# A change to a kernel

A Trainium2 kernel in raw Bass for eight cores. Each change is traced through the code before it is run; then its result is given, and at the end why.

## The reference

~~~python
import numpy as np
import jax
import jax.numpy as jnp
def _softmax(x, axis=-1):
    return jax.nn.softmax(x, axis=axis)
def _gelu(x):
    return jax.nn.gelu(x, approximate=True)
def _silu(x):
    return jax.nn.silu(x)
def _sigmoid(x):
    return jax.nn.sigmoid(x)
def _layernorm(x, axis=-1, eps=1e-5):
    m = jnp.mean(x, axis=axis, keepdims=True)
    v = jnp.var(x, axis=axis, keepdims=True)
    return (x - m) / jnp.sqrt(v + eps)
def _scatter_add(tgt, idx, src, axis=0):
    return tgt.at[idx].add(src)
def _segment_sum(src, seg, n):
    return jax.ops.segment_sum(src, seg, n)
kernel_name = 'mk_macaron_d1_jaxref_1024_ad44dd'
def setup_inputs(seed: int = 0):
    np.random.seed(seed)
    _w = jnp.asarray
    def _L0_attn_setup():
        import jax, jax.numpy as jnp
        import numpy as np
        EMBED_DIM = 1024
        NUM_HEADS = 16
        D_K = EMBED_DIM // NUM_HEADS
        MAX_LEN = 1024
        BATCH = 4
        SEQ = 1024
        key = jax.random.key(seed)
        ks = jax.random.split(key, 6)
        s = 1.0 / np.sqrt(EMBED_DIM)
        return {'x': jax.random.normal(ks[0], (BATCH, SEQ, EMBED_DIM), jnp.float32), 'Wq': jax.random.normal(ks[1], (EMBED_DIM, EMBED_DIM), jnp.float32) * s, 'bq': jnp.zeros((EMBED_DIM,), jnp.float32), 'Wk': jax.random.normal(ks[2], (EMBED_DIM, EMBED_DIM), jnp.float32) * s, 'bk': jnp.zeros((EMBED_DIM,), jnp.float32), 'Wv': jax.random.normal(ks[3], (EMBED_DIM, EMBED_DIM), jnp.float32) * s, 'bv': jnp.zeros((EMBED_DIM,), jnp.float32), 'Wo': jax.random.normal(ks[4], (EMBED_DIM, EMBED_DIM), jnp.float32) * s, 'bo': jnp.zeros((EMBED_DIM,), jnp.float32), 'rel_table': jax.random.normal(ks[5], (2 * MAX_LEN - 1, D_K), jnp.float32)}
    _L0_attn_in = _L0_attn_setup()
    def _L0_ffn_setup():
        import jax, jax.numpy as jnp
        import numpy as np
        DM = 1024
        NEXPERTS = 32
        EXPERTSETS = 4
        EXPERTSIZE = 32
        BATCH, SEQ = (4, 2048)
        key = jax.random.key(seed)
        k0, k1, k2, k3 = jax.random.split(key, 4)
        scale = 0.02
        x = jax.random.normal(k0, (BATCH, SEQ, DM), jnp.float32)
        controller = jax.random.normal(k1, (DM, NEXPERTS, EXPERTSETS), jnp.float32) * scale
        f1 = jax.random.normal(k2, (DM, NEXPERTS, EXPERTSETS, EXPERTSIZE), jnp.float32) * scale
        bias = jnp.zeros((NEXPERTS, EXPERTSETS, EXPERTSIZE), jnp.float32)
        f2 = jax.random.normal(k3, (NEXPERTS, EXPERTSETS, EXPERTSIZE, DM), jnp.float32) * scale
        return {'x': x, 'controller': controller, 'f1': f1, 'bias': bias, 'f2': f2}
    _L0_ffn_in = _L0_ffn_setup()
    _d = {
        "L0_attn_x": _L0_attn_in["x"],
        "L0_attn_Wq": _L0_attn_in["Wq"],
        "L0_attn_bq": _L0_attn_in["bq"],
        "L0_attn_Wk": _L0_attn_in["Wk"],
        "L0_attn_bk": _L0_attn_in["bk"],
        "L0_attn_Wv": _L0_attn_in["Wv"],
        "L0_attn_bv": _L0_attn_in["bv"],
        "L0_attn_Wo": _L0_attn_in["Wo"],
        "L0_attn_bo": _L0_attn_in["bo"],
        "L0_attn_rel_table": _L0_attn_in["rel_table"],
        "L0_ffn_controller": _L0_ffn_in["controller"],
        "L0_ffn_f1": _L0_ffn_in["f1"],
        "L0_ffn_bias": _L0_ffn_in["bias"],
        "L0_ffn_f2": _L0_ffn_in["f2"],
    }
    _x0 = _d["L0_attn_x"]
    _d["L0_attn_x"] = jax.random.normal(jax.random.fold_in(jax.random.key(seed), 1), (8, 2048, 1024), dtype=_x0.dtype)
    del _x0
    return _d
def reference(L0_attn_x, L0_attn_Wq, L0_attn_bq, L0_attn_Wk, L0_attn_bk, L0_attn_Wv, L0_attn_bv, L0_attn_Wo, L0_attn_bo, L0_attn_rel_table, L0_ffn_controller, L0_ffn_f1, L0_ffn_bias, L0_ffn_f2):
    def _L0_attn_ref(x, Wq, bq, Wk, bk, Wv, bv, Wo, bo, rel_table):
        import jax, jax.numpy as jnp
        import numpy as np
        EMBED_DIM = 1024
        NUM_HEADS = 16
        D_K = EMBED_DIM // NUM_HEADS
        MAX_LEN = 1024
        BATCH = 4
        SEQ = 1024
        b, n, e = x.shape
        h, d = (NUM_HEADS, D_K)
        def proj(W, bias):
            y = jnp.einsum('bne,fe->bnf', x, W) + bias
            return y.reshape(b, n, h, d).transpose(0, 2, 1, 3)
        Q = proj(Wq, bq)
        K = proj(Wk, bk)
        V = proj(Wv, bv)
        scores_content = jnp.einsum('bhid,bhjd->bhij', Q, K)
        pos = jnp.arange(n)
        rel_pos = jnp.clip(pos[:, None] - pos[None, :] + MAX_LEN - 1, 0, 2 * MAX_LEN - 2)
        rel_emb = rel_table[rel_pos]
        scores_pos = jnp.einsum('bhid,ijd->bhij', Q, rel_emb)
        scores = (scores_content + scores_pos) / np.sqrt(d).astype(np.float32)
        attn = jax.nn.softmax(scores, axis=-1)
        out = jnp.einsum('bhij,bhjd->bhid', attn, V)
        out = out.transpose(0, 2, 1, 3).reshape(b, n, e)
        return jnp.einsum('bne,fe->bnf', out, Wo) + bo
    def _L0_ffn_ref(x, controller, f1, bias, f2):
        import jax, jax.numpy as jnp
        import numpy as np
        DM = 1024
        NEXPERTS = 32
        EXPERTSETS = 4
        EXPERTSIZE = 32
        BATCH, SEQ = (4, 2048)
        B, L, d = x.shape
        t = controller.shape[1]
        g = L // t
        grouped = x.reshape(B, g, t, d)
        logits = jnp.einsum('bgtd,des->bgtes', grouped, controller)
        tie = jnp.linspace(0.0, 1e-06, t, dtype=logits.dtype).reshape(t, 1, 1)
        logits = logits + tie
        perm = (logits == jnp.max(logits, axis=-3, keepdims=True)).astype(x.dtype)
        perm = jax.lax.stop_gradient(perm)
        dispatched = jnp.einsum('bgtd,bgtes->bgesd', grouped, perm)
        inner = jax.nn.relu(jnp.einsum('bgesd,desf->bgesf', dispatched, f1) + bias)
        intermediate = jnp.einsum('bgesf,esfd->bgesd', inner, f2)
        out = jnp.einsum('bgesd,bgtes->bgtd', intermediate, perm)
        return out.reshape(B, L, d)
    x = L0_attn_x
    x = x + 0.5 * _L0_ffn_ref(_layernorm(x, axis=-1), L0_ffn_controller, L0_ffn_f1, L0_ffn_bias, L0_ffn_f2)
    x = x + _L0_attn_ref(_layernorm(x, axis=-1), L0_attn_Wq, L0_attn_bq, L0_attn_Wk, L0_attn_bk, L0_attn_Wv, L0_attn_bv, L0_attn_Wo, L0_attn_bo, L0_attn_rel_table)
    x = x + 0.5 * _L0_ffn_ref(_layernorm(x, axis=-1), L0_ffn_controller, L0_ffn_f1, L0_ffn_bias, L0_ffn_f2)
    return x
~~~

## The kernel

This version passes the check below. Parts that the changes do not touch are left out, as marked.

~~~python
import numpy as np
from contextlib import ExitStack
import concourse.bass as bass
import concourse.mybir as mybir
from concourse.bass_utils import run_bass_kernel_spmd
from concourse.ap import AP
F32 = mybir.dt.float32
AF = mybir.ActivationFunctionType
ALU = mybir.AluOpType
AX = mybir.AxisListType
S = 2048
DM = 1024
NPAIR = 8
NT = 16
NES = 128
TG = 32
FF = 32
NG = 64
QW = 2175
SCRW = 52736
class Bld:
    ENGS = ("sync", "gpsimd", "tensor", "vector", "scalar")
# ... lines 23 to 27 left out
        self.cnt = {}
    def sem(self, name):
        self.sems[name] = self.stack.enter_context(self.nc.semaphore(name))
        self.cnt[name] = 0
    def wait(self, eng, semname, val):
        if val is None or val <= 0:
            return
        s = self.sems[semname]
        self.th[eng].append(lambda e, s=s, v=val: e.wait_ge(s, v))
    def op(self, eng, fn, inc=None, n=1):
        if inc is None:
            self.th[eng].append(fn)
            return None
        self.cnt[inc] += n
        s = self.sems[inc]
        self.th[eng].append(lambda e, fn=fn, s=s, n=n: fn(e).then_inc(s, n))
        return self.cnt[inc]
    def dma(self, eng, out, in_, inc):
        return self.op(eng, lambda e, o=out, i=in_: e.dma_start(out=o, in_=i),
                       inc=inc, n=16)
def build_nc():
    nc = bass.Bass("TRN2", target_bir_lowering=False)
    x = nc.dram_tensor("x", [S, DM], F32, kind="ExternalInput").ap()
    wqt = nc.dram_tensor("wqt", [DM, DM], F32, kind="ExternalInput").ap()
    wkt = nc.dram_tensor("wkt", [DM, DM], F32, kind="ExternalInput").ap()
    wvt = nc.dram_tensor("wvt", [DM, DM], F32, kind="ExternalInput").ap()
    wot = nc.dram_tensor("wot", [DM, DM], F32, kind="ExternalInput").ap()
    bqs = nc.dram_tensor("bqs", [128, 8], F32, kind="ExternalInput").ap()
    bks = nc.dram_tensor("bks", [128, 8], F32, kind="ExternalInput").ap()
    bvrep = nc.dram_tensor("bvrep", [128, DM], F32, kind="ExternalInput").ap()
    borep = nc.dram_tensor("borep", [128, DM], F32, kind="ExternalInput").ap()
    gttd = nc.dram_tensor("gttd", [128, 2047], F32, kind="ExternalInput").ap()
    ctrlc = nc.dram_tensor("ctrlc", [128, 1024], F32, kind="ExternalInput").ap()
    f1p = nc.dram_tensor("f1p", [NES * FF, DM], F32, kind="ExternalInput").ap()
    f1bs = nc.dram_tensor("f1bs", [128, 32], F32, kind="ExternalInput").ap()
    f2r = nc.dram_tensor("f2r", [NES * FF, DM], F32, kind="ExternalInput").ap()
    identh = nc.dram_tensor("identh", [128, 128], F32, kind="ExternalInput").ap()
    maskh = nc.dram_tensor("maskh", [128, 128], F32, kind="ExternalInput").ap()
    tie4h = nc.dram_tensor("tie4h", [128, 128], F32, kind="ExternalInput").ap()
    out = nc.dram_tensor("out", [S, DM], F32, kind="ExternalOutput").ap()
    xs1 = nc.dram_tensor("xs1", [S, DM], F32).ap()
    xs2 = nc.dram_tensor("xs2", [S, DM], F32).ap()
    aofm = nc.dram_tensor("aofm", [DM, S], F32).ap()
    qsl = nc.dram_tensor("qsl", [3 * 256, QW], F32).ap()
    itb = nc.dram_tensor("itb", [NES * NG, DM], F32).ap()
    with ExitStack() as stack:
        SCR = stack.enter_context(nc.sbuf_tensor("SCR", [128, SCRW], F32))
        IDENT = stack.enter_context(nc.sbuf_tensor("IDENT", [128, 128], F32))
        TIE4 = stack.enter_context(nc.sbuf_tensor("TIE4", [128, 128], F32))
        EPS = stack.enter_context(nc.sbuf_tensor("EPS", [128, 1], F32))
        PS = stack.enter_context(nc.psum_tensor("PS", [128, 4096], F32))
        P1 = PS[:, 2560:3584]
        b = Bld(nc, stack)
        DMA_SEMS = ("ld", "sx", "so", "sp", "fba", "fbb", "fbc",
                    "fbd", "qwa", "qwb", "qwc", "gra", "grb", "grc",
                    "iwa", "iwb", "iwc", "xta", "xtb",
                    "aow", "aox", "yxa", "yxb", "yxc", "yxd",
                    "ysa", "ysb", "ysc", "ysd", "lxa", "lxb", "lxc", "lxd",
                    "rga", "rgb", "rgc", "rgd", "rha", "rhb", "rhc", "rhd",
                    "wka", "wva", "wqa")
        for s_ in DMA_SEMS + ("gm", "pe", "ac", "ve"):
            b.sem(s_)
        def barrier(eng):
            for s_ in DMA_SEMS + ("gm", "pe", "ac", "ve"):
                b.wait(eng, s_, b.cnt[s_])
        def scr(lo, hi, p0=0, p1=128):
            return SCR[p0:p1, lo:hi]
        BVR = 5120
        BQ = 7168
        BK = 7176
        STT = 7184
        XA = 7296
        HBASE = XA + 16384
        TAIL = HBASE + 16384
# ... lines 102 to 107 left out
        consts_gp = b.cnt["gm"]
        def ap(off, dims, p0=0, np_=128):
            return AP(SCR[:, :].tensor, p0 * SCRW + off, [[SCRW, np_]] + dims)
        def pap(off, dims, p0=0, np_=128):
            return AP(PS[:, :].tensor, PS[:, :].offset + p0 * 4096 + off,
                      [[4096, np_]] + dims)
        def wt(eng, *toks):
            for t in toks:
                if t is not None:
                    b.wait(eng, t[0], t[1])
        SEM = {"tensor": "pe", "scalar": "ac", "vector": "ve", "gpsimd": "gm"}
        def do(eng, fn, sig=True):
            if not sig:
                b.op(eng, fn)
                return None
            return (SEM[eng], b.op(eng, fn, inc=SEM[eng]))
        def dma(eng, out, in_, sem):
            return (sem, b.dma(eng, out, in_, sem))
        def mm(out, lhsT, rhs, start, stop, sig=False, tr=False):
            if tr:
                return do("tensor", lambda e: e.matmul(
                    out, lhsT, rhs, start=start, stop=stop,
                    is_transpose=True), sig)
            return do("tensor", lambda e: e.matmul(
                out, lhsT, rhs, start=start, stop=stop), sig)
        def emit_ln(src_hbm):
            for eng in Bld.ENGS:
                barrier(eng)
            SMALL = STT + 80
            LXS = ("lxa", "lxb", "lxc", "lxd")
            lx_ld = []
            for ch in range(4):
                src_ap = AP(src_hbm.tensor, src_hbm.offset + 512 * DM * ch,
                            [[DM, 128], [128 * DM, 4], [1, DM]])
                lx_ld.append(b.dma("sync",
                                   AP(SCR[:, :].tensor, XA + 4096 * ch,
                                      [[SCRW, 128], [DM, 4], [1, DM]]),
                                   src_ap, LXS[ch]))
            vsum = 0
            for ch in range(4):
                b.wait("vector", LXS[ch], lx_ld[ch])
                vsum = b.op("vector",
                            lambda e, ch=ch: e.reduce_sum(
                                scr(STT + 4 * ch, STT + 4 * ch + 4),
                                AP(SCR[:, :].tensor, XA + 4096 * ch,
                                   [[SCRW, 128], [DM, 4], [1, DM]]),
                                axis=AX.X),
                            inc="ve")
            for t in range(NT):
                b.wait("scalar", LXS[t // 4], lx_ld[t // 4])
                b.op("scalar",
                     lambda e, t=t: e.activation(
                         SCR[:, HBASE + 1024 * t:HBASE + 1024 * (t + 1)],
                         scr(XA + 1024 * t, XA + 1024 * (t + 1)),
                         AF.Square, accum_out=scr(STT + 16 + t, STT + 17 + t)),
                     inc="ac")
            acs = b.cnt["ac"]
            b.wait("vector", "ve", vsum)
            vmean = b.op("vector",
                         lambda e: e.tensor_scalar(
                             scr(STT + 32, STT + 48), scr(STT, STT + 16),
                             1.0 / DM, None, ALU.mult),
                         inc="ve")
            b.wait("vector", "ve", vmean)
            vmsq = b.op("vector",
                        lambda e: e.tensor_tensor(
                            scr(SMALL, SMALL + 16), scr(STT + 32, STT + 48),
                            scr(STT + 32, STT + 48), ALU.mult),
                        inc="ve")
            b.wait("vector", "ac", acs)
            b.wait("vector", "ve", vmsq)
            vvar = b.op("vector",
                        lambda e: e.scalar_tensor_tensor(
                            scr(STT + 48, STT + 64), scr(STT + 16, STT + 32),
                            1.0 / DM, scr(SMALL, SMALL + 16),
                            ALU.mult, ALU.subtract),
                        inc="ve")
            b.wait("scalar", "ve", vvar)
            b.wait("scalar", "gm", consts_gp)
            a1 = b.op("scalar",
                      lambda e: e.activation(scr(SMALL, SMALL + 16),
                                             scr(STT + 48, STT + 64),
                                             AF.Ln, bias=EPS[:, 0:1], scale=1.0),
                      inc="ac")
            b.wait("scalar", "ac", a1)
            a2 = b.op("scalar",
                      lambda e: e.activation(scr(STT + 64, STT + 80),
                                             scr(SMALL, SMALL + 16),
                                             AF.Exp, scale=-0.5),
                      inc="ac")
            b.wait("vector", "ac", a2)
            for t in range(NT):
                ht = b.op("vector",
                          lambda e, t=t: e.tensor_scalar(
                              scr(XA + 1024 * t, XA + 1024 * (t + 1)),
                              scr(XA + 1024 * t, XA + 1024 * (t + 1)),
                              scr(STT + 32 + t, STT + 33 + t),
                              scr(STT + 64 + t, STT + 65 + t),
                              ALU.subtract, ALU.mult),
                          inc="ve")
                b.wait("tensor", "ve", ht)
                b.wait("tensor", "ve", b.cnt["ve"])
                for m in range(8):
                    b.op("tensor",
                         lambda e, t=t, m=m: e.matmul(
                             P1[:, 128 * m:128 * (m + 1)],
                             scr(XA + 1024 * t + 128 * m,
                                 XA + 1024 * t + 128 * (m + 1)),
                             IDENT[:, :], start=True, stop=True,
                             is_transpose=True),
                         inc="pe")
                pev = b.cnt["pe"]
                b.wait("vector", "pe", pev)
                b.op("vector",
                     lambda e, t=t: e.tensor_copy(
                         AP(SCR[:, :].tensor, HBASE + 128 * t,
                            [[SCRW, 128], [2048, 8], [1, 128]]),
                         P1[:, 0:1024]),
                     inc="ve")
            return b.cnt["ve"]
        def emit_ffn(src_hbm, dst_hbm):
            PT, PRM, LG, BDM, BD, RM = 0, 2048, 4096, 4096, 4608, 4864
            D, H = XA, HBASE
            W1 = [TAIL + 2048 * i for i in range(4)]
            W2 = [TAIL + 2048 * i + 1024 for i in range(4)]
            ITS = (5120, TAIL + 8192, TAIL + 10240)
            CT, HFM = 5120, TAIL + 8192
            FB, MASK = TAIL + 12288, TAIL + 12320
            SUM, SQ, MEAN, VAR, RSTD, SMALL = (STT, STT + 16, STT + 32,
                                               STT + 48, STT + 64, STT + 80)
            for eng in Bld.ENGS:
                barrier(eng)
            ct_ld = dma("sync", ap(CT, [[1, 1024]]), ctrlc[:, :], "ld")
            LXS = ("lxa", "lxb", "lxc", "lxd")
            x_ld = []
# ... lines 243 to 249 left out
            WSEM = ("fba", "fbb", "fbc", "fbd")
# ... lines 251 to 265 left out
            nsing, sing_free = [0], [(), ()]
            def next_pair():
                k = npair[0] % 3
                npair[0] += 1
                return k
            def next_single():
                k = nsing[0] % 2
                nsing[0] += 1
                return k
# ... lines 275 to 287 left out
            def emit_h(ch):
                def st(base):
                    return scr(base + 4 * ch, base + 4 * ch + 4)
                wt("vector", sum_t[ch])
# ... lines 292 to 421 left out
            ITSEM = ("iwa", "iwb", "iwc")
# ... lines 423 to 456 left out
            def emit_f2(c):
                its = ITS[c % 3]
                wt("tensor", bd_t[c][1], bd_t[c][3])
                evs = []
                for nb in range(2):
                    k = next_pair()
                    wt("tensor", pair_free[k])
                    for half in range(2):
                        tok = mm(PS[:, 1024 * k + 512 * half:
                                    1024 * k + 512 * (half + 1)],
                                 ap(BD + 128 * (c % 2), [[1, 128]],
                                    64 * half, 64),
                                 ap(W2[c % 4] + 512 * nb, [[1, 512]],
                                    64 * half, 64),
                                 True, True, sig=(half == 1))
                    eng = "vector" if nb == 0 else "scalar"
                    wt(eng, tok, it_st.get(c - 3))
                    dst = ap(its + 512 * nb, [[1024, 2], [1, 512]])
                    src = PS[:, 1024 * k:1024 * (k + 1)]
                    if nb == 0:
                        ev = do("vector", lambda e, dst=dst, src=src:
                                e.tensor_copy(dst, src))
                    else:
                        ev = do("scalar", lambda e, dst=dst, src=src:
                                e.activation(dst, src, AF.Copy, scale=1.0))
                    pair_free[k] = ev
                    evs.append(ev)
                bd_free[c] = tok
                w_rd[c] = tok
                load_weights(c + 4)
                wt("gpsimd", *evs)
                it_st[c] = dma(
                    "gpsimd",
                    AP(itb.tensor, 4 * c * NG * DM,
                       [[DM, 128], [128 * DM, 2], [1, DM]]),
                    ap(its, [[1024, 2], [1, 1024]]), ITSEM[c % 3])
            for eg in range(4):
                emit_bdm(eg, 0)
                emit_bdm(eg, 1)
                for t in range(NT):
                    if t + 2 < NT:
                        emit_bdm(eg, t + 2)
                    emit_dispatch(eg, t)
# ... lines 500 to 507 left out
            IT = [D + 4096 * i for i in range(4)] + [H + 4096 * i
                                                     for i in range(4)]
            ISEM = ("rga", "rgb", "rgc", "rgd", "rha", "rhb", "rhc", "rhd")
            XT = [TAIL + 1024 * i for i in range(4)]
            XSEM = ("yxa", "yxb", "yxc", "yxd")
            SSEM = ("ysa", "ysb", "ysc", "ysd")
            last_pe = w_rd[31]
            wt("sync", last_pe, it_st[29], it_st[30], it_st[31])
            wt("gpsimd", last_pe)
            i_ld, x2_ld, c_t, s_t = {}, {}, {}, {}
            def load_it(t):
                if t >= NT:
                    return
                wt("sync", c_t.get(t - 8))
                i_ld[t] = dma("sync", ap(IT[t % 8], [[1, 4096]]),
                              AP(itb.tensor, 4 * t * DM,
                                 [[NG * DM, 128], [1, 4096]]), ISEM[t % 8])
            def load_x(t):
                if t >= NT:
                    return
                wt("gpsimd", s_t.get(t - 4))
                x2_ld[t] = dma("gpsimd", ap(XT[t % 4], [[1, 1024]]),
                               src_hbm[128 * t:128 * (t + 1), :], XSEM[t % 4])
            for t in range(7):
                load_it(t)
            for t in range(3):
                load_x(t)
            for t in range(NT):
                load_it(t + 7)
                load_x(t + 3)
                k = next_pair()
                wt("tensor", i_ld[t], pair_free[k])
                for nb in range(2):
                    for a in range(4):
                        tok = mm(pap(1024 * k + 512 * nb, [[1, 512]],
                                     32 * a, 32),
                                 ap(PRM + 128 * t + 32 * a, [[1, 32]]),
                                 ap(IT[t % 8] + 1024 * a + 512 * nb,
                                    [[1, 512]]),
                                 True, True, sig=(nb == 1 and a == 3))
                c_t[t] = tok
                wt("vector", tok, x2_ld[t])
                xo = ap(XT[t % 4], [[1, 1024]])
                y = do("vector", lambda e, xo=xo, k=k: e.scalar_tensor_tensor(
                    xo, PS[:, 1024 * k:1024 * (k + 1)], 0.5, xo,
                    ALU.mult, ALU.add))
                pair_free[k] = y
                wt("gpsimd", y)
                s_t[t] = dma("gpsimd", dst_hbm[128 * t:128 * (t + 1), :],
                             ap(XT[t % 4], [[1, 1024]]), SSEM[t % 4])
        def emit_attn(src_hbm, dst_hbm, hfm_ve):
            NEG = -3.0e38
            GT, AOT, BO2 = 0, 2048, 0
            PT = (3072, 4096)
            WQ, WK, WV = 6144, 46208, 47232
            SR = (XA, XA + 4096, XA + 8192)
            QT = XA + 12288
            KT = (TAIL + 2048, XA + 14336)
            VT = (TAIL + 4096, TAIL)
            QS = (TAIL + 8192, TAIL + 9472, TAIL + 10752)
            WO = TAIL + 2048
            AOF = HBASE
            XT = SR[2]
            MX, NM, ZZ, BQS = STT, STT + 16, STT + 32, STT + 48
            RZ, RB = TAIL + 12032, TAIL + 12160
            NIT = 16 * NPAIR
            BK_Q, BK_C, BK_T, BK_PV, BK_PJ = 0, 1024, 2048, 3072, 3584
            before = [(s_, b.cnt[s_]) for s_ in ("pe", "ac", "ve", "gm")]
            wt("tensor", ("ve", hfm_ve))
            wt("scalar", ("ve", hfm_ve), ("pe", b.cnt["pe"]))
            wt("vector", ("pe", b.cnt["pe"]))
            wt("gpsimd", *before)
            wt("sync", *before)
            def load_w(src, off, p, sem):
                return dma("sync", ap(off, [[128, 8], [1, 128]]),
                           AP(src.tensor, 128 * p,
                              [[DM, 128], [128 * DM, 8], [1, 128]]), sem)
            w_k = load_w(wkt, WK, 0, "wka")
            w_v = load_w(wvt, WV, 0, "wva")
            w_q = load_w(wqt, WQ, 0, "wqa")
            bv_ld = dma("sync", ap(BVR, [[1, 1024]]), bvrep[:, :], "sx")
            gt_ld = dma("sync", ap(GT, [[1, 2047]]), gttd[:, :], "ld")
            wt("vector", bv_ld)
            bq_tok = do("vector", lambda e: e.tensor_scalar(
                scr(BQS, BQS + 8), scr(BQ, BQ + 8), 0.125, None, ALU.mult))
            wt("scalar", bq_tok)
            state = {"pj": None, "q": [None] * 4, "k": [None, None],
                     "v": [None, None], "wk": w_k, "wv": w_v, "wq": w_q}
            def proj_qk_piece(p, dst, woff, bof, scale, wtok, nb, part):
                if part == 0:
                    wt("tensor", wtok, state["pj"])
                tok = None
                for m in (2 * part, 2 * part + 1):
                    tok = mm(PS[:, BK_PJ:BK_PJ + 512],
                             ap(woff + 128 * m, [[1, 128]]),
                             ap(HBASE + 2048 * m + 512 * nb, [[1, 512]]),
                             m == 0, m == 7, sig=(m == 7))
                if part < 3:
                    return None
                wt("scalar", tok)
                state["pj"] = do("scalar", lambda e: e.activation(
                    ap(dst + 512 * nb, [[1, 512]]), PS[:, BK_PJ:BK_PJ + 512],
                    AF.Identity, bias=scr(bof + p, bof + p + 1), scale=scale))
                return tok
            def proj_v_piece(p, c):
                wt("tensor", state["wv"] if c == 0 else None, state["pj"])
                tok = None
                for m in range(8):
                    tok = mm(PS[:, BK_PJ:BK_PJ + 128],
                             ap(HBASE + 2048 * m + 128 * c, [[1, 128]]),
                             ap(WV + 128 * m, [[1, 128]]),
                             m == 0, m == 7, sig=(m == 7))
                wt("vector", tok)
                state["pj"] = do("vector", lambda e: e.tensor_tensor(
                    ap(VT[p % 2] + 128 * c, [[1, 128]]),
                    PS[:, BK_PJ:BK_PJ + 128],
                    ap(BVR + 128 * p, [[1, 128]]), ALU.add))
                return tok
            def pieces_k(p):
                for nb in range(4):
                    for part in range(4):
                        def piece(nb=nb, part=part):
                            tok = proj_qk_piece(p, KT[p % 2], WK, BK, 1.0,
                                                state["wk"], nb, part)
                            if tok:
                                state["k"][p % 2] = state["pj"]
                            if tok and nb == 3 and p + 1 < NPAIR:
                                wt("sync", tok)
                                state["wk"] = load_w(wkt, WK, p + 1, "wka")
                        yield piece
            def pieces_v(p):
                for c in range(NT):
                    def piece(c=c):
                        tok = proj_v_piece(p, c)
                        state["v"][p % 2] = state["pj"]
                        if c == NT - 1 and p + 1 < NPAIR:
                            wt("sync", tok)
                            state["wv"] = load_w(wvt, WV, p + 1, "wva")
                    yield piece
            def pieces_q(p, nbs):
                for nb in nbs:
                    for part in range(4):
                        def piece(nb=nb, part=part):
                            tok = proj_qk_piece(p, QT, WQ, BQS, 0.125, state["wq"],
                                                nb, part)
                            if tok:
                                state["q"][nb] = state["pj"]
                            if tok and nb == 3 and p + 1 < NPAIR:
                                wt("sync", tok)
                                state["wq"] = load_w(wqt, WQ, p + 1, "wqa")
                        yield piece
            def window(q):
                if q <= 7:
                    return 0, 1151 + 128 * q, 896 - 128 * q
                return 128 * q - 896, 3071 - 128 * q, 0
# ... lines 663 to 683 left out
            QSSEM = ("qwa", "qwb", "qwc")
            def emit_qr(n, ci):
                p, q = n // 16, n % 16
                ch = qr_chunks(q)
                if ci >= len(ch):
                    return lambda: None
                o, wd, g, special = ch[ci]
                wt("tensor", state["q"][q // 4], qr_free[0], gt_ld)
                tok = None
                for h in range(2):
                    tok = mm(pap(BK_Q + 512 * h, [[1, wd]]),
                             ap(QT + 128 * q, [[1, 128]], 64 * h, 64),
                             ap(GT + g, [[1, wd]], 64 * h, 64),
                             True, True, sig=(h == 1))
                def evict():
                    slot = nqs[0] % 3
                    nqs[0] += 1
                    fill_first = special and q >= 8
                    base = QS[slot] + (128 if fill_first else 0)
                    wt("scalar", tok, qs_free[slot])
                    ev = do("scalar", lambda e: e.activation(
                        ap(base, [[640, 2], [1, wd]]),
                        pap(BK_Q, [[512, 2], [1, wd]]), AF.Copy, scale=1.0))
                    if special:
                        col = 0 if fill_first else wd - 1
                        fo = QS[slot] if fill_first else QS[slot] + wd
                        ev = do("scalar", lambda e: e.activation(
                            ap(fo, [[640, 2], [1, 128]]),
                            pap(BK_Q + col, [[512, 2], [0, 128]]),
                            AF.Copy, scale=1.0))
                    qr_free[0] = ev
                    od, wdd = o, wd
                    if special:
                        wdd = wd + 128
                        od = o - 128 if fill_first else o
                    wt("sync", ev)
                    if n >= 3 and ci == 0:
                        wt("sync", rd_tok[n - 3])
                    qs_free[slot] = dma(
                        "sync",
                        AP(qsl.tensor, (n % 3) * 256 * QW + od,
                           [[QW, 128], [128 * QW, 2], [1, wdd]]),
                        ap(QS[slot], [[640, 2], [1, wdd]]), QSSEM[slot])
                    wr_tok.setdefault(n, []).append(qs_free[slot])
                return evict
            def band(q):
                lo = max(0, 128 * (q - 8))
                hi = min(S, 128 * (q + 9))
                return lo, hi
            RDSEM = ("gra", "grb", "grc")
# ... lines 734 to 747 left out
            def sr(n, off, dims, h=None):
                if h is None:
                    return ap(SR[n % 3] + off, [[2048, 2]] + dims)
                return ap(SR[n % 3] + 2048 * h + off, dims)
# ... lines 752 to 819 left out
            def emit_rz(n):
                wt("tensor", z_tok[n], pv_free[0], rz_tok[0])
                tok = mm(PS[:, BK_PV + 128:BK_PV + 256], ap(RB, [[1, 128]]),
                         IDENT[:, :], True, True, sig=True, tr=True)
                rz_ps[0] = tok
            def evict_rz():
                wt("scalar", rz_ps[0], pv_free[0])
                rz_tok[0] = do("scalar", lambda e: e.activation(
                    ap(RZ, [[1, 128]]), PS[:, BK_PV + 128:BK_PV + 256],
                    AF.Copy, scale=1.0))
# ... lines 830 to 864 left out
            def emit_pv(n, g):
# ... lines 866 to 880 left out
                if g == 3:
# ... lines 882 to 886 left out
                    pv_free[0] = do("vector", lambda e: e.tensor_tensor(
                        ap(AOT + 512 * slot + 128 * (q % 4), [[1, 128]]),
                        PS[:, BK_PV:BK_PV + 128],
                        ap(RZ, [[1, 128]]), ALU.mult))
                    if q % 4 == 3:
                        wt("gpsimd", pv_free[0])
                        ao_tok[slot] = dma(
                            "gpsimd",
                            AP(aofm.tensor, 128 * p * S + 512 * (q // 4),
                               [[S, 128], [1, 512]]),
                            ap(AOT + 512 * slot, [[1, 512]]),
                            "aow" if slot == 0 else "aox")
                        last_ao[0] = ao_tok[slot]
            for piece in [*pieces_k(0), *pieces_q(0, range(4)), *pieces_v(0)]:
                piece()
            for n in (0, 1):
                for ci in range(4):
# ... lines 904 to 906 left out
            for n in range(NIT):
                p, q = n // 16, n % 16
                if q == 0:
                    queue = []
                    if p > 0:
                        queue += pieces_q(p, (3,))
                    if p + 1 < NPAIR:
                        queue += pieces_k(p + 1)
                        queue += pieces_v(p + 1)
                        queue += pieces_q(p + 1, range(3))
                    done = 0
# ... lines 918 to 972 left out
            XSEM = ("xta", "xtb")
            SSEM = ("so", "sp")
# ... lines 975 to 980 left out
            for t in range(NT):
# ... lines 982 to 996 left out
                y = do("vector", lambda e, xo=xo: e.tensor_tensor(
                    ap(xo, [[1, 1024]]), ap(xo, [[1, 1024]]),
                    ap(BO2, [[1, 1024]]), ALU.add))
                wt("sync", y)
                st_tok[t] = dma("sync", dst_hbm[128 * t:128 * (t + 1), :],
                                ap(xo, [[1, 1024]]), SSEM[t % 2])
                if t + 2 < NT:
                    wt("sync", st_tok[t])
                    xt_ld[t + 2] = dma("sync", ap(xo, [[1, 1024]]),
                                       src_hbm[128 * (t + 2):128 * (t + 3), :],
                                       XSEM[t % 2])
        for eng in ("vector", "scalar", "tensor", "gpsimd"):
            b.wait(eng, "ld", consts_ld)
        emit_ffn(x, xs1)
        emit_attn(xs1, xs2, emit_ln(xs1))
        emit_ffn(xs2, out)
        for s_ in ("so", "sp", "ysa", "ysb", "ysc", "ysd"):
            b.wait("sync", s_, b.cnt[s_])
        with nc.Block() as block:
            @block.sync
            def _(sync):
                for f in b.th["sync"]:
                    f(sync)
            @block.gpsimd
            def _(gpsimd):
                for f in b.th["gpsimd"]:
                    f(gpsimd)
            @block.tensor
            def _(tensor):
                for f in b.th["tensor"]:
                    f(tensor)
            @block.vector
            def _(vector):
                for f in b.th["vector"]:
                    f(vector)
            @block.scalar
            def _(scalar):
                for f in b.th["scalar"]:
                    f(scalar)
    return nc
def _host_prep(inputs):
# ... lines 1038 to 1058 left out
    g["tie4h"] = np.broadcast_to(np.tile(tie, 4), (128, 128))
# ... lines 1060 to 1070 left out
    return np.stack(outs, axis=0).astype(np.float32)
~~~

## The check

Each version is built for the chip and then run in the instruction-level simulator with its race detector on. The run must end, and the outputs must be finite and agree with the reference within bounds. A version can fail by a data race, a semaphore race, a deadlock, NaN or inf, wrong values, a read of memory that it has not written, or a refusal by the build. The simulator fills memory that was never written with NaN and refuses most reads of bytes that still belong to an earlier tile.

## Change 1, to the kernel above

~~~diff
--- before.py
+++ after.py
@@ -76,7 +76,6 @@
         TIE4 = stack.enter_context(nc.sbuf_tensor("TIE4", [128, 128], F32))
         EPS = stack.enter_context(nc.sbuf_tensor("EPS", [128, 1], F32))
         PS = stack.enter_context(nc.psum_tensor("PS", [128, 4096], F32))
-        P1 = PS[:, 2560:3584]
         b = Bld(nc, stack)
         DMA_SEMS = ("ld", "sx", "so", "sp", "fba", "fbb", "fbc",
                     "fbd", "qwa", "qwb", "qwc", "gra", "grb", "grc",
@@ -130,102 +129,36 @@
                     is_transpose=True), sig)
             return do("tensor", lambda e: e.matmul(
                 out, lhsT, rhs, start=start, stop=stop), sig)
-        def emit_ln(src_hbm):
-            for eng in Bld.ENGS:
-                barrier(eng)
-            SMALL = STT + 80
-            LXS = ("lxa", "lxb", "lxc", "lxd")
-            lx_ld = []
-            for ch in range(4):
-                src_ap = AP(src_hbm.tensor, src_hbm.offset + 512 * DM * ch,
-                            [[DM, 128], [128 * DM, 4], [1, DM]])
-                lx_ld.append(b.dma("sync",
-                                   AP(SCR[:, :].tensor, XA + 4096 * ch,
-                                      [[SCRW, 128], [DM, 4], [1, DM]]),
-                                   src_ap, LXS[ch]))
-            vsum = 0
-            for ch in range(4):
-                b.wait("vector", LXS[ch], lx_ld[ch])
-                vsum = b.op("vector",
-                            lambda e, ch=ch: e.reduce_sum(
-                                scr(STT + 4 * ch, STT + 4 * ch + 4),
-                                AP(SCR[:, :].tensor, XA + 4096 * ch,
-                                   [[SCRW, 128], [DM, 4], [1, DM]]),
-                                axis=AX.X),
-                            inc="ve")
-            for t in range(NT):
-                b.wait("scalar", LXS[t // 4], lx_ld[t // 4])
-                b.op("scalar",
-                     lambda e, t=t: e.activation(
-                         SCR[:, HBASE + 1024 * t:HBASE + 1024 * (t + 1)],
-                         scr(XA + 1024 * t, XA + 1024 * (t + 1)),
-                         AF.Square, accum_out=scr(STT + 16 + t, STT + 17 + t)),
-                     inc="ac")
-            acs = b.cnt["ac"]
-            b.wait("vector", "ve", vsum)
-            vmean = b.op("vector",
-                         lambda e: e.tensor_scalar(
-                             scr(STT + 32, STT + 48), scr(STT, STT + 16),
-                             1.0 / DM, None, ALU.mult),
-                         inc="ve")
-            b.wait("vector", "ve", vmean)
-            vmsq = b.op("vector",
-                        lambda e: e.tensor_tensor(
-                            scr(SMALL, SMALL + 16), scr(STT + 32, STT + 48),
-                            scr(STT + 32, STT + 48), ALU.mult),
-                        inc="ve")
-            b.wait("vector", "ac", acs)
-            b.wait("vector", "ve", vmsq)
-            vvar = b.op("vector",
-                        lambda e: e.scalar_tensor_tensor(
-                            scr(STT + 48, STT + 64), scr(STT + 16, STT + 32),
-                            1.0 / DM, scr(SMALL, SMALL + 16),
-                            ALU.mult, ALU.subtract),
-                        inc="ve")
-            b.wait("scalar", "ve", vvar)
-            b.wait("scalar", "gm", consts_gp)
-            a1 = b.op("scalar",
-                      lambda e: e.activation(scr(SMALL, SMALL + 16),
-                                             scr(STT + 48, STT + 64),
-                                             AF.Ln, bias=EPS[:, 0:1], scale=1.0),
-                      inc="ac")
-            b.wait("scalar", "ac", a1)
-            a2 = b.op("scalar",
-                      lambda e: e.activation(scr(STT + 64, STT + 80),
-                                             scr(SMALL, SMALL + 16),
-                                             AF.Exp, scale=-0.5),
-                      inc="ac")
-            b.wait("vector", "ac", a2)
-            for t in range(NT):
-                ht = b.op("vector",
-                          lambda e, t=t: e.tensor_scalar(
-                              scr(XA + 1024 * t, XA + 1024 * (t + 1)),
-                              scr(XA + 1024 * t, XA + 1024 * (t + 1)),
-                              scr(STT + 32 + t, STT + 33 + t),
-                              scr(STT + 64 + t, STT + 65 + t),
-                              ALU.subtract, ALU.mult),
-                          inc="ve")
-                b.wait("tensor", "ve", ht)
-                b.wait("tensor", "ve", b.cnt["ve"])
-                for m in range(8):
-                    b.op("tensor",
-                         lambda e, t=t, m=m: e.matmul(
-                             P1[:, 128 * m:128 * (m + 1)],
-                             scr(XA + 1024 * t + 128 * m,
-                                 XA + 1024 * t + 128 * (m + 1)),
-                             IDENT[:, :], start=True, stop=True,
-                             is_transpose=True),
-                         inc="pe")
-                pev = b.cnt["pe"]
-                b.wait("vector", "pe", pev)
-                b.op("vector",
-                     lambda e, t=t: e.tensor_copy(
-                         AP(SCR[:, :].tensor, HBASE + 128 * t,
-                            [[SCRW, 128], [2048, 8], [1, 128]]),
-                         P1[:, 0:1024]),
-                     inc="ve")
-            return b.cnt["ve"]
-        def emit_ffn(src_hbm, dst_hbm):
+        def emit_ln_tile(t, src, dst, ready, dst_free):
+            SUM, SQ, MEAN, VAR, RSTD, SMALL = (STT, STT + 16, STT + 32,
+                                               STT + 48, STT + 64, STT + 80)
+            def st(base):
+                return scr(base + t, base + t + 1)
+            x_ap, h_ap = ap(src, [[1, 1024]]), ap(dst, [[1, 1024]])
+            wt("scalar", ready, *dst_free)
+            sq = do("scalar", lambda e: e.activation(
+                h_ap, x_ap, AF.Square, accum_out=st(SQ)))
+            wt("vector", ready)
+            v = do("vector", lambda e: e.reduce_sum(st(SUM), x_ap, axis=AX.X))
+            wt("vector", v)
+            v = do("vector", lambda e: e.tensor_scalar(
+                st(MEAN), st(SUM), 1.0 / DM, None, ALU.mult))
+            wt("vector", v)
+            v = do("vector", lambda e: e.tensor_tensor(
+                st(SMALL), st(MEAN), st(MEAN), ALU.mult))
+            wt("vector", v, sq)
+            v = do("vector", lambda e: e.scalar_tensor_tensor(
+                st(VAR), st(SQ), 1.0 / DM, st(SMALL), ALU.mult, ALU.subtract))
+            wt("scalar", v)
+            a = do("scalar", lambda e: e.activation(
+                st(VAR), st(VAR), AF.Ln, bias=EPS[:, 0:1], scale=1.0))
+            wt("scalar", a)
+            a = do("scalar", lambda e: e.activation(
+                st(RSTD), st(VAR), AF.Exp, scale=-0.5))
+            wt("vector", a)
+            return do("vector", lambda e: e.tensor_scalar(
+                h_ap, x_ap, st(MEAN), st(RSTD), ALU.subtract, ALU.mult))
+        def emit_ffn(src_hbm):
             PT, PRM, LG, BDM, BD, RM = 0, 2048, 4096, 4096, 4608, 4864
             D, H = XA, HBASE
             W1 = [TAIL + 2048 * i for i in range(4)]
@@ -505,36 +438,38 @@
                     if cl > 0:
                         emit_f2(c - 1)
             emit_f2(31)
-            IT = [D + 4096 * i for i in range(4)] + [H + 4096 * i
-                                                     for i in range(4)]
+            return dict(last=(w_rd[31], it_st[29], it_st[30], it_st[31]),
+                        next_pair=next_pair, pair_free=pair_free)
+        def emit_combine(ffn, src_hbm, dst_hbm, IT, XT, per_tile=None):
+            PRM = 2048
+            NI, NX = len(IT), len(XT)
             ISEM = ("rga", "rgb", "rgc", "rgd", "rha", "rhb", "rhc", "rhd")
-            XT = [TAIL + 1024 * i for i in range(4)]
             XSEM = ("yxa", "yxb", "yxc", "yxd")
             SSEM = ("ysa", "ysb", "ysc", "ysd")
-            last_pe = w_rd[31]
-            wt("sync", last_pe, it_st[29], it_st[30], it_st[31])
-            wt("gpsimd", last_pe)
-            i_ld, x2_ld, c_t, s_t = {}, {}, {}, {}
+            next_pair, pair_free = ffn["next_pair"], ffn["pair_free"]
+            wt("sync", *ffn["last"])
+            wt("gpsimd", *ffn["last"])
+            i_ld, x2_ld, c_t, s_t, used = {}, {}, {}, {}, {}
             def load_it(t):
                 if t >= NT:
                     return
-                wt("sync", c_t.get(t - 8))
-                i_ld[t] = dma("sync", ap(IT[t % 8], [[1, 4096]]),
+                wt("sync", c_t.get(t - NI))
+                i_ld[t] = dma("sync", ap(IT[t % NI], [[1, 4096]]),
                               AP(itb.tensor, 4 * t * DM,
-                                 [[NG * DM, 128], [1, 4096]]), ISEM[t % 8])
+                                 [[NG * DM, 128], [1, 4096]]), ISEM[t % NI])
             def load_x(t):
                 if t >= NT:
                     return
-                wt("gpsimd", s_t.get(t - 4))
-                x2_ld[t] = dma("gpsimd", ap(XT[t % 4], [[1, 1024]]),
-                               src_hbm[128 * t:128 * (t + 1), :], XSEM[t % 4])
-            for t in range(7):
+                wt("gpsimd", s_t.get(t - NX), *used.get(t - NX, ()))
+                x2_ld[t] = dma("gpsimd", ap(XT[t % NX], [[1, 1024]]),
+                               src_hbm[128 * t:128 * (t + 1), :], XSEM[t % NX])
+            for t in range(NI - 1):
                 load_it(t)
-            for t in range(3):
+            for t in range(NX - 1):
                 load_x(t)
             for t in range(NT):
-                load_it(t + 7)
-                load_x(t + 3)
+                load_it(t + NI - 1)
+                load_x(t + NX - 1)
                 k = next_pair()
                 wt("tensor", i_ld[t], pair_free[k])
                 for nb in range(2):
@@ -542,20 +477,23 @@
                         tok = mm(pap(1024 * k + 512 * nb, [[1, 512]],
                                      32 * a, 32),
                                  ap(PRM + 128 * t + 32 * a, [[1, 32]]),
-                                 ap(IT[t % 8] + 1024 * a + 512 * nb,
+                                 ap(IT[t % NI] + 1024 * a + 512 * nb,
                                     [[1, 512]]),
                                  True, True, sig=(nb == 1 and a == 3))
                 c_t[t] = tok
                 wt("vector", tok, x2_ld[t])
-                xo = ap(XT[t % 4], [[1, 1024]])
+                xo = ap(XT[t % NX], [[1, 1024]])
                 y = do("vector", lambda e, xo=xo, k=k: e.scalar_tensor_tensor(
                     xo, PS[:, 1024 * k:1024 * (k + 1)], 0.5, xo,
                     ALU.mult, ALU.add))
                 pair_free[k] = y
                 wt("gpsimd", y)
                 s_t[t] = dma("gpsimd", dst_hbm[128 * t:128 * (t + 1), :],
-                             ap(XT[t % 4], [[1, 1024]]), SSEM[t % 4])
-        def emit_attn(src_hbm, dst_hbm, hfm_ve):
+                             ap(XT[t % NX], [[1, 1024]]), SSEM[t % NX])
+                if per_tile is not None:
+                    used[t] = per_tile(t, XT[t % NX], y)
+            return [s_t[t] for t in range(NT - NX, NT)]
+        def emit_attn(ffn, in_hbm, src_hbm, dst_hbm):
             NEG = -3.0e38
             GT, AOT, BO2 = 0, 2048, 0
             PT = (3072, 4096)
@@ -572,12 +510,9 @@
             RZ, RB = TAIL + 12032, TAIL + 12160
             NIT = 16 * NPAIR
             BK_Q, BK_C, BK_T, BK_PV, BK_PJ = 0, 1024, 2048, 3072, 3584
-            before = [(s_, b.cnt[s_]) for s_ in ("pe", "ac", "ve", "gm")]
-            wt("tensor", ("ve", hfm_ve))
-            wt("scalar", ("ve", hfm_ve), ("pe", b.cnt["pe"]))
-            wt("vector", ("pe", b.cnt["pe"]))
-            wt("gpsimd", *before)
-            wt("sync", *before)
+            HX = (TAIL, TAIL + 1024)
+            next_pair, pair_free = ffn["next_pair"], ffn["pair_free"]
+            wt("sync", *ffn["last"])
             def load_w(src, off, p, sem):
                 return dma("sync", ap(off, [[128, 8], [1, 128]]),
                            AP(src.tensor, 128 * p,
@@ -586,16 +521,17 @@
             w_v = load_w(wvt, WV, 0, "wva")
             w_q = load_w(wqt, WQ, 0, "wqa")
             bv_ld = dma("sync", ap(BVR, [[1, 1024]]), bvrep[:, :], "sx")
-            gt_ld = dma("sync", ap(GT, [[1, 2047]]), gttd[:, :], "ld")
             wt("vector", bv_ld)
             bq_tok = do("vector", lambda e: e.tensor_scalar(
                 scr(BQS, BQS + 8), scr(BQ, BQ + 8), 0.125, None, ALU.mult))
             wt("scalar", bq_tok)
+            h_tok = {}
             state = {"pj": None, "q": [None] * 4, "k": [None, None],
                      "v": [None, None], "wk": w_k, "wv": w_v, "wq": w_q}
             def proj_qk_piece(p, dst, woff, bof, scale, wtok, nb, part):
                 if part == 0:
-                    wt("tensor", wtok, state["pj"])
+                    wt("tensor", wtok, state["pj"], h_tok[4 * nb + 2],
+                       h_tok[4 * nb + 3])
                 tok = None
                 for m in (2 * part, 2 * part + 1):
                     tok = mm(PS[:, BK_PJ:BK_PJ + 512],
@@ -610,7 +546,8 @@
                     AF.Identity, bias=scr(bof + p, bof + p + 1), scale=scale))
                 return tok
             def proj_v_piece(p, c):
-                wt("tensor", state["wv"] if c == 0 else None, state["pj"])
+                wt("tensor", state["wv"] if c == 0 else None, state["pj"],
+                   h_tok[c])
                 tok = None
                 for m in range(8):
                     tok = mm(PS[:, BK_PJ:BK_PJ + 128],
@@ -897,8 +834,47 @@
                             ap(AOT + 512 * slot, [[1, 512]]),
                             "aow" if slot == 0 else "aox")
                         last_ao[0] = ao_tok[slot]
-            for piece in [*pieces_k(0), *pieces_q(0, range(4)), *pieces_v(0)]:
+            hx_t, tr_t = {}, {}
+            todo = []
+            pk, pq, pv = (list(pieces_k(0)), list(pieces_q(0, range(4))),
+                          list(pieces_v(0)))
+            def emit_h_tr(t):
+                k = next_pair()
+                wt("tensor", hx_t[t], pair_free[k])
+                for m in range(8):
+                    tok = mm(PS[:, 1024 * k + 128 * m:1024 * k + 128 * (m + 1)],
+                             ap(HX[t % 2] + 128 * m, [[1, 128]]),
+                             IDENT[:, :], True, True, sig=(m == 7), tr=True)
+                tr_t[t] = tok
+                wt("scalar", tok)
+                h_tok[t] = do("scalar", lambda e: e.activation(
+                    ap(HBASE + 128 * t, [[2048, 8], [1, 128]]),
+                    PS[:, 1024 * k:1024 * (k + 1)], AF.Copy, scale=1.0))
+                pair_free[k] = h_tok[t]
+                if t % 4 == 3:
+                    nb = t // 4
+                    todo.extend(pk[4 * nb:4 * nb + 4] + pq[4 * nb:4 * nb + 4]
+                                + pv[4 * nb:4 * nb + 4])
+            def per_tile(t, src, y):
+                if t >= 1:
+                    emit_h_tr(t - 1)
+                hx_t[t] = emit_ln_tile(t, src, HX[t % 2], y,
+                                       (tr_t.get(t - 2),))
+                for _ in range(3):
+                    if todo:
+                        todo.pop(0)()
+                return (hx_t[t],)
+            stores = emit_combine(ffn, in_hbm, src_hbm, SR,
+                                  [TAIL + 8192 + 1024 * i for i in range(3)],
+                                  per_tile)
+            emit_h_tr(NT - 1)
+            wt("sync", ("pe", b.cnt["pe"]))
+            gt_ld = dma("sync", ap(GT, [[1, 2047]]), gttd[:, :], "ld")
+            for piece in todo:
                 piece()
+            qr_free[0], c_free[0], t_free[0] = pair_free
+            wt("scalar", *stores)
+            wt("gpsimd", ("pe", b.cnt["pe"]), ("ve", b.cnt["ve"]))
             for n in (0, 1):
                 for ci in range(4):
                     emit_qr(n, ci)()
@@ -1007,9 +983,12 @@
                                        XSEM[t % 2])
         for eng in ("vector", "scalar", "tensor", "gpsimd"):
             b.wait(eng, "ld", consts_ld)
-        emit_ffn(x, xs1)
-        emit_attn(xs1, xs2, emit_ln(xs1))
-        emit_ffn(xs2, out)
+        ffn = emit_ffn(x)
+        emit_attn(ffn, x, xs1, xs2)
+        ffn = emit_ffn(xs2)
+        emit_combine(ffn, xs2, out,
+                     [XA + 4096 * i for i in range(8)],
+                     [TAIL + 1024 * i for i in range(4)])
         for s_ in ("so", "sp", "ysa", "ysb", "ysc", "ysd"):
             b.wait("sync", s_, b.cnt[s_])
         with nc.Block() as block:
~~~

### Trace

1. Hunks in order.
   - `P1` is dropped. It was a view of PSUM columns 2560..3583, used only by `emit_ln`.
   - `emit_ln` goes, with its all-engine `barrier` calls. `emit_ln_tile` comes in, using columns SUM STT, SQ +16, MEAN +32, VAR +48, RSTD +64 and SMALL +80, indexed by t.
   - `emit_ffn` stops after `emit_f2(31)` and returns its tokens. `emit_combine` takes `IT`, `XT` and a `per_tile` hook.
   - `emit_attn` loses the `before` waits, gains `HX = (TAIL, TAIL + 1024)`, moves `gt_ld`, and adds `h_tok` waits in both projections.
   - The prologue becomes transposes plus a `todo` list inside the combine, followed by hand-over waits.
   - The driver calls change to match.

2. Address map. BVR is 5120..6143, WQ 6144..7167, BQ 7168, BK 7176, STT 7184, XA 7296, HBASE 23680 and TAIL 40064. WK is 46208 = TAIL+6144 and WV is TAIL+7168. SR is XA, XA+4096 and XA+8192. QT is XA+12288. KT[0] is TAIL+2048, VT[0] is TAIL+4096, and VT[1] = TAIL lies under HX. The combine's XT is TAIL+8192..11263, under QS.

3. Are the early weight loads safe? WK and WV lie on W1[3]/W2[3], last read by `emit_f2(31)`. WQ and BVR lie on ITS[0], last stored as c=30. `wt("sync", *ffn["last"])` names `w_rd[31]`, `it_st[30]` and the two others. Matmuls complete in order, so these loads are covered.

4. Combine buffers, NI=3. Loads 0 and 1 are issued first. Trip 0 issues load 2, and trip 1 issues load 3, waiting on `c_t[0]`. A middle trip, t=7, issues load 9 into slot 0 after `c_t[6]`. The last load, 15, waits on `c_t[12]`. Each `ISEM` has one transfer in flight. SR ends at XA+12287, so QT is disjoint from it.

5. XT, NX=3. Load 3 waits on `s_t[0]` and `used[0] = (hx_t[0],)`. That normalise follows both the Square read (through `wt("vector", v, sq)`) and the sum. Load 15 waits on `s_t[12]`, and the returned stores are 13, 14 and 15. `wt("scalar", *stores)` precedes the first QS write, so the slot reuse and the later reads of xs1 are ordered.

6. HX. The Square into HX[t%2] waits on `tr_t[t-2]`. For t=0 it waits on y, which follows the combine matmuls and so every W1[0]/W2[0] read. At t=2, `emit_h_tr(1)` has been emitted and `tr_t[0]` exists. VT[1] is first written for pair 1, well after transpose 15. No unprotected overwrite appears.

7. PSUM. Transposes and combine share pairs 0..2 (banks 0..5) through `next_pair` and `pair_free`. Projections use columns 3584.., bank 7. The first projection has `state["pj"]` None. Can it collide with an FFN read of bank 7? The tensor engine has by then waited on `hx_t` and `h_tok[3]`, late tokens of both evacuating engines, so the old reads are finished. The groups of one bank stay serial because pieces pop in list order, and transposes between parts touch other banks. `qr_free[0], c_free[0], t_free[0] = pair_free` matches BK_Q=0, BK_C=1024 and BK_T=2048. The initial list and `c_free` are on lines not shown.

8. Projection inputs. For nb=0, four transposes fill HBASE columns 0..511 of each m. `todo` gets pk, pq and pv only at t%4==3, and the piece waits on `h_tok[3]`, whose `ac` count implies tiles 0..2. For nb=3 the pieces run after `emit_h_tr(15)`. `h_tok[c]` exists for every V piece.

9. GT. The load over the FFN's PT waits for the `pe` count after transpose 15, and `emit_qr` waits on `gt_ld`. `wt("gpsimd", ("pe", ...), ("ve", ...))` stands before the reads into SR. Sync has no cycle: its `load_it` waits name earlier matmuls. EPS's wait on `consts_gp` left with `emit_ln`, but the `emit_ffn` barrier already waits for `gm` on every engine.

10. Statistics columns. Who else owns STT+48? The unchanged line `MX, NM, ZZ, BQS = STT, STT + 16, STT + 32, STT + 48` places BQS at STT+48..55. Before the change, `emit_ln` was evaluated as an argument, so its last use of VAR preceded `bq_tok`. After it, `bq_tok` writes `scr(BQS, BQS + 8)` near the top of `emit_attn`, ahead of every `emit_ln_tile`.

11. By hand. Tile 0 runs `scalar_tensor_tensor` into `st(VAR)` = STT+48, then the in-place Ln over `st(VAR)`. Column BQS+0 now holds ln(var+eps) of row p of tile 0. Tile 1 destroys BQS+1, and tile 7 destroys BQS+7. Is BQS rebuilt afterwards? The printed new prologue has no second write; after the combine come `emit_h_tr(NT - 1)`, `gt_ld`, the pieces and the waits. The hidden softmax lines cannot be read, but pair 0's first Q pieces run before any of them.

12. The reader. `pieces_q` calls `proj_qk_piece(p, QT, WQ, BQS, 0.125, ...)`, whose activation uses `bias=scr(bof + p, bof + p + 1)`. First use is nb=0, p=0, after tile 3 has been transposed, so column 0 is already replaced. Later pairs read columns 1..7, replaced as well.

13. Is it a race instead? The vector write of column 0 precedes the scalar Ln through `wt("scalar", v)`, and scalar waits for `a` before the Exp, well ahead of the Q eviction. Column 0 is not written again by the LN, and columns 1..7 are read only for later pairs, after all tiles. The accesses are ordered and the bytes are simply the wrong ones.

14. Size of the error. bq is zero, so the right bias is 0. Row variances over 1024 samples scatter about 1 by roughly 0.044, and the log scatters the same. Scaled Q has entries near 0.125, so the stray bias is about a third of them. Over 64 dimensions, against K plus the relative table, scores move by about 0.5. The term differs per key, so softmax does not cancel it. Attention output (about 0.06) would move by about 0.03 against a residual near 1, and the second FFN's argmax can flip. All of it is finite: variance near 1 keeps Ln finite.

15. Weighing. Buffer hand-overs, banks and semaphore waits close in the printed lines. The overlap of VAR with BQS is certain on every schedule and gives ordered, finite, wrong Q biases. The remaining doubt is how wide the bounds are, since the shift in the final output is a few per cent. The forecast is wrong values.

Verdict before the run: it gives wrong values (chance of passing: 9 in 100).

### Result

The version gave wrong values.

~~~text
output 0 (8, 2048, 1024): relative error 3.607e-02 (under 2e-2 is asked for); farthest at (0, 917, 504): -0.19955381751060486 for -0.6764635443687439
~~~

## Trying a fix

Steps 10 to 12 found the fault: `st(VAR)` at STT+48 overwrites BQS before Q reads it, consistent with relative error 3.607e-02 against 2e-2. BQS needs columns outside the statistics: STT+96..103 lie past SMALL and below XA; a late write would miss the early Q pieces.

~~~diff
--- before.py
+++ after.py
@@ -507,5 +507,5 @@
             AOF = HBASE
             XT = SR[2]
-            MX, NM, ZZ, BQS = STT, STT + 16, STT + 32, STT + 48
+            MX, NM, ZZ, BQS = STT, STT + 16, STT + 32, STT + 96
             RZ, RB = TAIL + 12032, TAIL + 12160
             NIT = 16 * NPAIR
~~~

The six statistics fields of 16 columns end at STT+95, and XA is STT+112, so BQS at STT+96..103 survives all sixteen tiles. The write, its semaphore and the reader stay the same, so no count changes. The remaining risks are a left-out line that uses those columns and a second numeric fault under the first. Both look small, because the printed hand-overs close and the size of the error fits the stray bias. Chance of passing: 90 in 100.

The patched version passed the check.

The run confirms that giving `BQS` its own eight columns brings the output within bounds in the simulator; the patched version was not run on a chip. It cures the fault: the bias write, its token and the Q reader keep their order, and the moved layer norm stays inside the combine. It gives up no overlap, only eight columns of the gap below `XA`. That no left-out line uses those columns is likely, not read.

## Why change 1 failed

The deciding rule is that a column holds one live value at a time; it comes from the code, where the scaled bias must last until the Q piece of its pair has read it. In the passing kernel, `emit_ln(xs1)` was evaluated as an argument and finished with `VAR` before `bq_tok` was issued. A chip would follow the same ordered writes and compute the same wrong biases.

The trace in hindsight. The forecast was right. Step 10 decided it, and steps 11 to 13 hold: they followed the columns to the Q bias and excluded a race. Recounted: sqrt(2/1024) is 0.044, and 8 × 0.044 × sqrt(2) is 0.5, as step 14 has it. Its 0.03 shift and the argmax flip are estimates that no run isolates. The result settles step 15's doubt about the bounds. Step 7 left the start of the initial list and of `c_free` to unseen lines, and step 9 took the place and engine of the reads into SR from lines that are not printed; the patched version, which differs only in `BQS`, passed in the simulator with those hand-overs unchanged.

To carry over. When a phase is moved inside another that owns scratch columns, list both phases' offsets and check that no value, here a scaled bias, is still to be read once the moved code has written its columns.
